# Reworked start-up of a raw Bass Winograd convolution with group norm: weight transform split between ScalarE and VectorE, per-unit first statistics, reordered loads and prologue

A Trainium2 kernel in raw Bass, reviewed for correctness before it was run.

## The reference

~~~python
import numpy as np
import jax
import jax.numpy as jnp
def _softmax(x, axis=-1):
    return jax.nn.softmax(x, axis=axis)
def _gelu(x):
    return jax.nn.gelu(x, approximate=True)
def _silu(x):
    return jax.nn.silu(x)
def _sigmoid(x):
    return jax.nn.sigmoid(x)
def _layernorm(x, axis=-1, eps=1e-5):
    m = jnp.mean(x, axis=axis, keepdims=True)
    v = jnp.var(x, axis=axis, keepdims=True)
    return (x - m) / jnp.sqrt(v + eps)
def _scatter_add(tgt, idx, src, axis=0):
    return tgt.at[idx].add(src)
def _segment_sum(src, seg, n):
    return jax.ops.segment_sum(src, seg, n)
kernel_name = 'mk_conv_preact_d1_conv_nchw192_834165'
def setup_inputs(seed: int = 0):
    np.random.seed(seed)
    _w = jnp.asarray
    def _rec_inputs():
        import jax
        import jax.numpy as jnp
        _gk = jax.random.key(seed)
        x = -0.000357 + 1 * jax.random.normal(jax.random.fold_in(_gk, 1), (32, 192, 56, 56), jnp.float32)
        return x
    x = _rec_inputs()
    def _L0_conv_setup():
        import jax, jax.numpy as jnp
        import numpy as np
        B, CIN, H, W = (32, 192, 56, 56)
        COUT, K, PAD, STRIDE = (192, 3, 1, 1)
        key = jax.random.key(seed)
        k1, k2 = jax.random.split(key, 2)
        x = jax.random.normal(k1, (B, CIN, H, W), dtype=jnp.float32)
        weight = jax.random.normal(k2, (COUT, CIN * K * K), dtype=jnp.float32) * 0.02
        bias = jnp.zeros((COUT,), dtype=jnp.float32)
        return {'x': x, 'weight': weight, 'bias': bias}
    _L0_conv_all = _L0_conv_setup()
    _L0_conv_in = {k: v for k, v in _L0_conv_all.items() if k in ('weight', 'bias', )}
    del _L0_conv_all
    return {
        "x": x,
        "L0_conv_weight": _L0_conv_in["weight"],
        "L0_conv_bias": _L0_conv_in["bias"],
    }
def reference(x, L0_conv_weight, L0_conv_bias):
    import jax
    import jax.numpy as jnp
    def _L0_conv_ref(x, weight, bias):
        import jax, jax.numpy as jnp
        import numpy as np
        B, CIN, H, W = (32, 192, 56, 56)
        COUT, K, PAD, STRIDE = (192, 3, 1, 1)
        xp = jnp.pad(x, ((0, 0), (0, 0), (PAD, PAD), (PAD, PAD)))
        Bn, C, Hp, Wp = xp.shape
        Ho = (Hp - K) // STRIDE + 1
        Wo = (Wp - K) // STRIDE + 1
        patches = jnp.stack([xp[:, :, i:i + Ho * STRIDE:STRIDE, j:j + Wo * STRIDE:STRIDE] for i in range(K) for j in range(K)], axis=2)
        cols = patches.reshape(Bn, C * K * K, Ho * Wo)
        out = jnp.einsum('bkl,ok->bol', cols, weight) + bias[None, :, None]
        return out.reshape(Bn, COUT, Ho, Wo)
    def _gn(v, G=32, eps=1e-5):
        B_, C_, H_, W_ = v.shape
        g = v.reshape(B_, G, C_ // G, H_, W_)
        m = jnp.mean(g, axis=(2, 3, 4), keepdims=True)
        s = jnp.var(g, axis=(2, 3, 4), keepdims=True)
        return ((g - m) / jnp.sqrt(s + eps)).reshape(v.shape)
    def _ln_c(v, eps=1e-6):
        m = jnp.mean(v, axis=1, keepdims=True)
        s = jnp.var(v, axis=1, keepdims=True)
        return (v - m) / jnp.sqrt(s + eps)
    def _ln_t(v, eps=1e-5):
        m = jnp.mean(v, axis=-1, keepdims=True)
        s = jnp.var(v, axis=-1, keepdims=True)
        return (v - m) / jnp.sqrt(s + eps)
    def _to_tokens(v):
        B_, C_, H_, W_ = v.shape
        return v.reshape(B_, C_, H_ * W_).transpose(0, 2, 1)
    def _from_tokens(t, like):
        B_, C_, H_, W_ = like.shape
        return t.transpose(0, 2, 1).reshape(B_, C_, H_, W_)
    x = x + _L0_conv_ref(_gn(x), L0_conv_weight, L0_conv_bias)
    return x
_drawn_inputs = setup_inputs
def setup_inputs(seed=0):
    import zlib
    import numpy as np
    out = dict(_drawn_inputs(seed))
    spreads = {'L0_conv_bias': (0.0, 0.1)}
    factors = {}
    for name, (base, spread) in spreads.items():
        noise = np.random.default_rng([zlib.crc32(name.encode()), seed]).standard_normal(out[name].shape)
        drawn = base * np.exp(spread * noise) if base else spread * noise
        out[name] = jnp.asarray(drawn.astype(out[name].dtype))
    for name, factor in factors.items():
        out[name] = (out[name] * factor).astype(out[name].dtype)
    return out
~~~

## The kernel before

This version passed the check below.

~~~python
from contextlib import ExitStack
import numpy as np
import concourse.bass as bass
from concourse import mybir
F32 = mybir.dt.float32
F16 = mybir.dt.float16
BF16 = mybir.dt.bfloat16
I32 = mybir.dt.int32
ALU = mybir.AluOpType
ACT = mybir.ActivationFunctionType
AX = mybir.AxisListType
P = 128
IMAGES, CH, H, W = 32, 192, 56, 56
REST = CH - P
GROUPS, EPS = 32, 1e-5
PER_GROUP = CH // GROUPS
KX = 3
TAPS = 3 * KX
PAIRS = IMAGES // 2
OUT = 4
POINTS = OUT + 2
TILES = (4, 4, 4, 2)
STEPS = len(TILES)
FIRST_ROW = [OUT * sum(TILES[:j]) for j in range(STEPS)]
MAXT = max(TILES)
WP = W + 2
assert OUT * sum(TILES) == H
SLOT = {1: 0, 3: 1, 2: 2, 4: 3, 0: 4, 5: 5}
BANKS = POINTS // 2
A, B, R = 0, 1, 2
V_SCALE = 32.0
U_SCALE = 2.0 ** 14
LEAST = 2.0 ** -100
EXPONENT = 0x7F800000
PROLOGUE = [(R, 0), (A, 0), (B, 0), (R, 1)]
LEAD = len(PROLOGUE)
def group_matrices():
    a = np.arange(P) // PER_GROUP
    r = (P + np.arange(P) % REST) // PER_GROUP
    image = np.arange(P) // REST
    aa = a[:, None] == a[None]
    ra = r[:, None] == a[None]
    ar = a[:, None] == r[None]
    rr = (r[:, None] == r[None]) & (image[:, None] == image[None])
    mats = [aa, ra & (image[:, None] == 0), ra & (image[:, None] == 1),
            ar & (image[None] == 0), ar & (image[None] == 1), rr]
    return (np.stack(mats, axis=1) / PER_GROUP).astype(np.float32)
AA, RA0, RA1, AR0, AR1, RR = range(6)
def preact_conv(nc, x, w_rows, w_cols, bias, matrices, identity, out):
    with ExitStack() as ctx:
        def sb(name, shape, dt=F32):
            return ctx.enter_context(nc.sbuf_tensor(name, shape, dt))
        def sem(name):
            return ctx.enter_context(nc.semaphore(name))
        xt = sb("xt", [P, 2, 3, H, W])
        norm = sb("norm", [P, 2, OUT * MAXT + 2, W])
        diff = sb("diff", [P, MAXT, OUT, W])
        quad = sb("quad", [P, MAXT, 2, W])
        v = sb("v", [P, MAXT, POINTS, W])
        va = sb("va", [P, 2, 2, 2, MAXT, POINTS, WP], F16)
        vr = sb("vr", [P, 2, MAXT, POINTS, WP], F16)
        st = sb("st", [P, 2, 2, 2, MAXT, POINTS, WP], F16)
        m13 = sb("m13", [P, 2, 2 * MAXT * W])
        sums = sb("sums", [P, 2, 2 * MAXT * W])
        difs = sb("difs", [P, 2, 2 * MAXT * W])
        part = sb("part", [P, MAXT, OUT, W])
        ua = sb("ua", [P, 2, POINTS, KX, CH], F16)
        ur = sb("ur", [P, POINTS, KX, CH], F16)
        ul = sb("ul", [P, POINTS, CH], F16)
        us = sb("us", [P, POINTS, CH], F16)
        mats = sb("mats", [P, 6, P])
        ident = sb("ident", [P, P])
        ones = sb("ones", [P, P])
        biases = sb("biases", [P, 2])
        unscale = sb("unscale", [P, 2])
        minus = sb("minus", [P, 2])
        scales = sb("scales", [P, 6, 2])
        diag = sb("diag", [P, 2, P])
        row_scale = sb("row_scale", [P, CH])
        unread = sb("unread", [P, H * W], BF16)
        total = sb("total", [P, 3])
        neg_mean = sb("neg_mean", [P, 3])
        squares = sb("squares", [P, 3])
        ch_mean = sb("ch_mean", [P, 3])
        ch_var = sb("ch_var", [P, 3])
        mean = sb("mean", [P, 3])
        dev = sb("dev", [P, 3])
        spread = sb("spread", [P, 3])
        ve = sb("ve", [P, 3])
        sd = sb("sd", [P, 3])
        r0 = sb("r0", [P, 3])
        r1 = sb("r1", [P, 3])
        rstd = sb("rstd", [P, 2, 3])
        shift = sb("shift", [P, 2, 3])
        flat = xt[:, 1, :, :, :].rearrange("p u h w -> p (u h w)")
        WIDE = TAPS * CH
        wr = [flat[:, i * WIDE:(i + 1) * WIDE] for i in (0, 1)]
        wc = [flat[:, i * WIDE:(i + 1) * WIDE].rearrange("p (i k o) -> p i k o", i=3, k=KX)
              for i in (2, 3)]
        FU = POINTS * KX * CH
        assert FU == 2 * WIDE
        u = flat[:, 0:FU].rearrange("p (s k o) -> p s k o", s=POINTS, k=KX)
        low_rest = flat[:, 4 * WIDE:4 * WIDE + FU // 2].bitcast(F16)\
            .rearrange("p (s k o) -> p s k o", s=POINTS, k=KX)
        ps = ctx.enter_context(nc.psum_tensor("ps", [P, 8, 512], F32))
        STAT = 2 * BANKS
        x_loaded = [[sem(f"x_loaded{p}{t}") for t in range(3)] for p in range(2)]
        rows_loaded = sem("rows_loaded")
        cols_loaded = sem("cols_loaded")
        const_loaded = sem("const_loaded")
        cleared = sem("cleared")
        set_dve = sem("set_dve")
        diag_ready = sem("diag_ready")
        spread_out = sem("spread_out")
        weights_ready = sem("weights_ready")
        summed = sem("summed")
        moments_in = sem("moments_in")
        moments_out = sem("moments_out")
        var_ready = sem("var_ready")
        sd_ready = sem("sd_ready")
        stat_dve = sem("stat_dve")
        rstd_ready = sem("rstd_ready")
        sp_passed = sem("sp_passed")
        edged = sem("edged")
        normed = sem("normed")
        diffed = sem("diffed")
        v_ready = sem("v_ready")
        high_ready = sem("high_ready")
        low_ready = [sem(f"low_ready{t}") for t in range(3)]
        stacked = [sem("stacked0"), sem("stacked1")]
        products = sem("products")
        m13_ready = sem("m13_ready")
        halves = sem("halves")
        combined = sem("combined")
        residual = sem("residual")
        finished = sem("finished")
        y_stored = [sem("y_stored0"), sem("y_stored1")]
        STACK_INC = 8 * 16
        UNIT_INC = [16, 16, 32]
        PAIR_STORED = STEPS * sum(UNIT_INC)
        FREE = 2
        CREDIT = 16
        def outside(j):
            return (j == 0) + (j == STEPS - 1)
        def edges_before(j, t):
            order = [(R, 0), (A, 0), (B, 0), (R, 1), (A, 1), (B, 1), (R, 2), (A, 2), (B, 2), (R, 3), (A, 3), (B, 3)]
            return sum(outside(jj) for _, jj in order[:order.index((t, j)) + 1])
        block = ctx.enter_context(nc.Block())
        @block.sync
        def _(sp):
            def load(first, par):
                for t in (A, B):
                    sp.dma_start(xt[:, par, t], x[bass.ds(first + t, 1), 0:P].rearrange("n c h w -> (n c) h w"))\
                      .then_inc(x_loaded[par][t], 16)
                for i in (0, 1):
                    sp.dma_start(xt[i * REST:(i + 1) * REST, par, R],
                                 x[bass.ds(first + i, 1), P:CH].rearrange("n c h w -> (n c) h w"))\
                      .then_inc(x_loaded[par][R], 16)
            def store(first, par, t, j):
                rows = slice(FIRST_ROW[j], FIRST_ROW[j] + OUT * TILES[j])
                if t != R:
                    sp.dma_start(out[bass.ds(first + t, 1), 0:P, rows].rearrange("n c h w -> (n c) h w"),
                                 xt[:, par, t, rows]).then_inc(y_stored[par], 16)
                else:
                    for i in (0, 1):
                        sp.dma_start(out[bass.ds(first + i, 1), P:CH, rows].rearrange("n c h w -> (n c) h w"),
                                     xt[i * REST:(i + 1) * REST, par, t, rows]).then_inc(y_stored[par], 16)
            def stack(j, sp_):
                n = TILES[j] * POINTS * WP
                for i in (0, 1):
                    mine = slice(i * REST, (i + 1) * REST)
                    high = vr[mine, 0].rearrange("p t s c -> p (t s c)")
                    low = vr[mine, 1].rearrange("p t s c -> p (t s c)")
                    s1 = st[:, sp_, i, 0].rearrange("p t s c -> p (t s c)")
                    s2 = st[:, sp_, i, 1].rearrange("p t s c -> p (t s c)")
                    sp.dma_start(s1[0:REST, 0:n], high[:, 0:n]).then_inc(stacked[sp_], 16)
                    sp.dma_start(s1[REST:P, 0:n], low[:, 0:n]).then_inc(stacked[sp_], 16)
                    sp.dma_start(s2[0:REST, 0:n], high[:, 0:n]).then_inc(stacked[sp_], 16)
                    sp.dma_start(s2[REST:P, 0:n - 1], high[:, 1:n]).then_inc(stacked[sp_], 16)
            sp.dma_start(wr[0], w_rows[0:P]).then_inc(rows_loaded, 16)
            for i in (0, 1):
                sp.dma_start(wr[1][i * REST:(i + 1) * REST], w_rows[P:CH]).then_inc(rows_loaded, 16)
            sp.dma_start(mats[:], matrices).then_inc(const_loaded, 16)
            sp.dma_start(ident[:], identity).then_inc(const_loaded, 16)
            sp.dma_start(biases[:, 0:1], bias[0:P]).then_inc(const_loaded, 16)
            for i in (0, 1):
                sp.dma_start(biases[i * REST:(i + 1) * REST, 1:2], bias[P:CH]).then_inc(const_loaded, 16)
            load(0, 0)
            sp.dma_start(wc[0], w_cols[0:P]).then_inc(cols_loaded, 16)
            for i in (0, 1):
                sp.dma_start(wc[1][i * REST:(i + 1) * REST], w_cols[P:CH]).then_inc(cols_loaded, 16)
            for par in (0, 1):
                sp.sem_inc(y_stored[par], CREDIT)
            for k in (0, 1):
                sp.wait_ge(low_ready[R], k + 1)
                stack(k, k % 2)
            sp.wait_ge(weights_ready, 1)
            def body(m, last=False):
                for par in (0, 1):
                    final = last and par == 1
                    first = 4 * m + 2 * par
                    if not final:
                        sp.wait_ge(y_stored[1 - par], PAIR_STORED * (m + par) + CREDIT)
                        sp.sem_inc(sp_passed, 1)
                        load(first + 2, 1 - par)
                    for j in range(STEPS):
                        k = 8 * m + 4 * par + j
                        for t in (A, B, R):
                            sp.wait_ge(finished, 3 * k + t + 1 + FREE)
                            sp.sem_inc(sp_passed, 1)
                            store(first, par, t, j)
                        if not (final and j >= 2):
                            sp.wait_ge(low_ready[R], k + 3)
                            sp.sem_inc(sp_passed, 1)
                            sp.wait_ge(products, 3 * BANKS * (k + 1))
                            stack((j + 2) % STEPS, j % 2)
            with sp.Fori(0, PAIRS // 2 - 1) as m:
                body(m)
            body(PAIRS // 2 - 1, last=True)
            for par in (0, 1):
                sp.wait_ge(y_stored[par], PAIR_STORED * PAIRS // 2 + CREDIT)
        @block.tensor
        def _(pe):
            def average(rnd):
                src = (ch_mean, spread)[rnd]
                terms = [(A, [(AA, A), (RA0, R)]), (B, [(AA, B), (RA1, R)]), (R, [(AR0, A), (AR1, B), (RR, R)])]
                for t, parts in terms:
                    for i, (mat, s) in enumerate(parts):
                        mm = nc.tensor.matmul(ps[:, STAT + rnd, t:t + 1], mats[:, mat], src[:, s:s + 1],
                                              start=(i == 0), stop=(i == len(parts) - 1))
                mm.then_inc(moments_out, 1)
            def bank_of_products(b, g_par, t, j):
                n, kp = TILES[j], j % 2
                images = (t,) if t != R else (0, 1)
                couts = slice(0, P) if t != R else slice(P, CH)
                for s in (2 * b, 2 * b + 1):
                    at_cols = slice((s % 2) * n * W, (s % 2 + 1) * n * W)
                    def parts(i, part, kx):
                        return va[:, kp, i, part, 0:n, s, kx:kx + W]
                    def stacks(i, which, kx):
                        return st[:, kp, i, which, 0:n, s, kx:kx + W]
                    terms = []
                    for kx in range(KX):
                        terms += [(ua[:, 0, s, kx, couts], parts, 0, kx),
                                  (ua[:, 1, s, kx, couts], parts, 0, kx),
                                  (ua[:, 0, s, kx, couts], parts, 1, kx)]
                    terms += [(ur[:, s, kx, couts], stacks, 0, kx) for kx in range(KX)]
                    terms += [(ul[:, s, couts], stacks, 0, KX - 1), (us[:, s, couts], stacks, 1, 0)]
                    for i_term, (lhs, tile_of, which, kx) in enumerate(terms):
                        for i in images:
                            at = slice(0, P) if t != R else slice(i * REST, (i + 1) * REST)
                            mm = nc.tensor.matmul(ps[at, BANKS * g_par + b, at_cols], lhs, tile_of(i, which, kx),
                                                  start=(i_term == 0), stop=(i_term == len(terms) - 1))
                mm.then_inc(products, 1)
            pe.wait_ge(const_loaded, 80)
            pe.wait_ge(cleared, 1)
            pe.wait_ge(diag_ready, 1)
            nc.tensor.matmul(ps[:, 0, 0:P], ones[:], diag[:, 0], start=True, stop=True)
            nc.tensor.matmul(ps[:, 1, 0:REST], ones[0:REST], diag[0:REST, 1, 0:REST], start=True, stop=True)\
              .then_inc(spread_out, 1)
            for rnd in (0, 1):
                pe.wait_ge(moments_in, rnd + 1)
                average(rnd)
            pe.wait_ge(weights_ready, 1)
            def body(n, last=False):
                for j in range(STEPS):
                    k = STEPS * n + j
                    for t in (A, B, R):
                        g_par = (j + t) % 2
                        if t != R:
                            pe.wait_ge(low_ready[t], k + 1)
                        if t == A:
                            pe.wait_ge(stacked[j % 2], STACK_INC * (2 * n + j // 2 + 1))
                        for b in range(BANKS):
                            rnd = {(2, B, 0): 0, (2, R, 0): 1}.get((j, t, b))
                            if rnd is not None and not last:
                                pe.wait_ge(moments_in, 2 * n + 3 + rnd)
                                average(rnd)
                            pe.wait_ge((m13_ready, halves, finished)[b], 3 * k + t + 1)
                            bank_of_products(b, g_par, t, j)
            with pe.Fori(0, PAIRS - 1) as n:
                body(n)
            body(PAIRS - 1, last=True)
        @block.scalar
        def _(act):
            SUM_STEPS = 7
            def x_flat(par, t):
                return xt[:, par, t].rearrange("p h w -> p (h w)")
            def sum_x(p, par, t, m):
                act.wait_ge(x_loaded[par][t], UNIT_INC[t] * (m + 1))
                if not (isinstance(p, int) and p == 0 and t == A):
                    act.wait_ge(summed, SUM_STEPS * p + t)
                nc.scalar.activation(unread[:], x_flat(par, t), ACT.Copy, accum_out=total[:, t:t + 1])\
                  .then_inc(summed, 1)
            def negate_means(p):
                act.wait_ge(summed, SUM_STEPS * p + 3)
                nc.scalar.mul(neg_mean[:], total[:], -1.0 / (H * W)).then_inc(summed, 1)
            def sum_squares(p, par, t):
                act.wait_ge(summed, SUM_STEPS * p + 4 + t)
                nc.scalar.activation(unread[:], x_flat(par, t), ACT.Square, bias=neg_mean[:, t:t + 1],
                                     accum_out=squares[:, t:t + 1]).then_inc(summed, 1)
            def deviation(p):
                act.wait_ge(var_ready, p + 1)
                nc.scalar.activation(sd[:], ve[:], ACT.Sqrt).then_inc(sd_ready, 1)
            def normalise(q_par, t, par, j):
                first, n = FIRST_ROW[j] - 1, OUT * TILES[j] + 2
                top, bottom = max(first, 0), min(first + n, H)
                nc.scalar.activation(norm[:, q_par, top - first:bottom - first], xt[:, par, t, top:bottom],
                                     ACT.Identity, bias=shift[:, par, t:t + 1], scale=rstd[:, par, t:t + 1])\
                  .then_inc(normed, 1)
            def high(q, t, j):
                n = TILES[j]
                act.wait_ge(v_ready, q + 1)
                to = va[:, j % 2, t, 0, 0:n] if t != R else vr[:, 0, 0:n]
                nc.scalar.copy(to[:, :, :, 1:1 + W].rearrange("p t s c -> p (t s) c"),
                               v[:, 0:n].rearrange("p t s c -> p (t s) c")).then_inc(high_ready, 1)
            for t in (A, B, R):
                sum_x(0, 0, t, 0)
            negate_means(0)
            for t in (A, B, R):
                sum_squares(0, 0, t)
            deviation(0)
            act.wait_ge(cleared, 3)
            act.wait_ge(const_loaded, 80)
            act.wait_ge(rstd_ready, 1)
            normalise(0, R, 0, 0)
            following = PROLOGUE[1:] + [(A, 1)]
            for q, (t, k) in enumerate(PROLOGUE):
                if q:
                    act.wait_ge(v_ready, q)
                nt, nk = following[q]
                normalise((q + 1) % 2, nt, 0, nk)
                if (t, k) == (R, 1):
                    act.wait_ge(stacked[0], STACK_INC)
                high(q, t, k)
            def m1_m3(k, j, t):
                n, g_par, c = TILES[j] * W, (j + t) % 2, t // 2
                act.wait_ge(products, BANKS * (3 * k + t) + 1)
                act.wait_ge(halves, 3 * k + t + 1)
                bank = ps[:, BANKS * g_par]
                nc.scalar.activation(m13[:, g_par, 0:n], bank[:, 0:n], ACT.Identity,
                                     bias=biases[:, c:c + 1], scale=unscale[:, c:c + 1])
                nc.scalar.mul(m13[:, g_par, n:2 * n], bank[:, n:2 * n], unscale[:, c:c + 1])\
                  .then_inc(m13_ready, 1)
            act.wait_ge(weights_ready, 1)
            m1_m3(0, 0, A)
            def body(m, last=False):
                for par in (0, 1):
                    final = last and par == 1
                    p, p_par = 2 * m + par + 1, 1 - par
                    for j in range(STEPS):
                        k = 8 * m + 4 * par + j
                        for t in (A, B, R):
                            if (j, t) == (2, B) and not final:
                                deviation(p)
                            ahead = {A: 1, B: 1, R: 2}[t]
                            if not (final and j + ahead >= STEPS):
                                if t == R:
                                    act.wait_ge(stacked[(j + 1) % 2],
                                                STACK_INC * (4 * m + 2 * par + (j + 1) // 2 + 1))
                                high(LEAD + 3 * k + t, t, (j + ahead) % STEPS)
                            if t != R:
                                m1_m3(k, j, t + 1)
                            elif not (final and j == STEPS - 1):
                                m1_m3(k + 1, (j + 1) % STEPS, A)
                            nt, nj = (t + 1) % 3, j + {A: 1, B: 2, R: 2}[t]
                            if (j, t) == (2, B) and not final:
                                act.wait_ge(rstd_ready, p + 1)
                            if not (final and nj >= STEPS):
                                normalise((LEAD + j + t + 1) % 2, nt, (par + nj // STEPS) % 2, nj % STEPS)
                            if final:
                                continue
                            if (j, t) == (0, B):
                                sum_x(p, p_par, A, m + par)
                            if (j, t) == (0, R):
                                sum_x(p, p_par, B, m + par)
                                sum_x(p, p_par, R, m + par)
                            if (j, t) == (1, A):
                                negate_means(p)
                                sum_squares(p, p_par, A)
                            if (j, t) == (1, B):
                                sum_squares(p, p_par, B)
                                sum_squares(p, p_par, R)
            with act.Fori(0, PAIRS // 2 - 1) as m:
                body(m)
            body(PAIRS // 2 - 1, last=True)
        @block.vector
        def _(dve):
            setup_steps = [0]
            def link(ins):
                setup_steps[0] += 1
                ins.then_inc(set_dve, 1)
                dve.wait_ge(set_dve, setup_steps[0])
            CHAIN = 13
            def link_stat(ins, p, i):
                ins.then_inc(stat_dve, 1)
                dve.wait_ge(stat_dve, CHAIN * p + i)
            def channel_moments(p):
                dve.wait_ge(summed, 7 * p + 7)
                link_stat(nc.vector.tensor_scalar(ch_mean[:], neg_mean[:], -1.0, None, ALU.mult), p, 1)
                link_stat(nc.vector.tensor_scalar(ch_var[:], squares[:], 1.0 / (H * W), None, ALU.mult), p, 2)
                dve.sem_inc(moments_in, 1)
            def group_mean(p):
                dve.wait_ge(moments_out, 2 * p + 1)
                link_stat(nc.vector.tensor_copy(mean[:], ps[:, STAT, 0:3]), p, 3)
                link_stat(nc.vector.tensor_tensor(dev[:], ch_mean[:], mean[:], ALU.subtract), p, 4)
                link_stat(nc.vector.tensor_tensor(dev[:], dev[:], dev[:], ALU.mult), p, 5)
                link_stat(nc.vector.tensor_tensor(spread[:], dev[:], ch_var[:], ALU.add), p, 6)
                dve.sem_inc(moments_in, 1)
            def group_var(p):
                dve.wait_ge(moments_out, 2 * p + 2)
                link_stat(nc.vector.tensor_scalar(ve[:], ps[:, STAT + 1, 0:3], EPS, None, ALU.add), p, 7)
                dve.sem_inc(var_ready, 1)
            def group_rstd(p, par):
                dve.wait_ge(sd_ready, p + 1)
                link_stat(nc.vector.reciprocal(r0[:], sd[:]), p, 8)
                link_stat(nc.vector.tensor_tensor(r1[:], ve[:], r0[:], ALU.mult), p, 9)
                link_stat(nc.vector.scalar_tensor_tensor(r1[:], r1[:], -0.5, r0[:], ALU.mult, ALU.mult), p, 10)
                link_stat(nc.vector.tensor_scalar(r1[:], r1[:], V_SCALE, 1.5 * V_SCALE, ALU.mult, ALU.add), p, 11)
                link_stat(nc.vector.tensor_tensor(rstd[:, par], r0[:], r1[:], ALU.mult), p, 12)
                link_stat(nc.vector.scalar_tensor_tensor(shift[:, par], mean[:], -1.0, rstd[:, par],
                                                         ALU.mult, ALU.mult), p, 13)
                dve.sem_inc(rstd_ready, 1)
            def set_edges(q_par, j):
                if j == 0:
                    nc.vector.memset(norm[:, q_par, 0], 0.0).then_inc(edged, 1)
                if j == STEPS - 1:
                    nc.vector.memset(norm[:, q_par, OUT * TILES[j] + 1], 0.0).then_inc(edged, 1)
            def differences(q, q_par, j, p, t):
                n = TILES[j]
                dve.wait_ge(normed, q + 1)
                if outside(j):
                    dve.wait_ge(edged, 6 * p + edges_before(j, t))
                g = norm[:, q_par]
                nc.vector.tensor_tensor(diff[:, 0:n].rearrange("p t i c -> p (t i c)"),
                                        g[:, 2:OUT * n + 2].rearrange("p h c -> p (h c)"),
                                        g[:, 0:OUT * n].rearrange("p h c -> p (h c)"), ALU.subtract)
                d12 = g[:, 1:1 + OUT * n].rearrange("p (t i) c -> p t (i c)", i=OUT)[:, :, 0:2 * W]
                d34 = g[:, 1:1 + OUT * n].rearrange("p (t i) c -> p t (i c)", i=OUT)[:, :, 2 * W:4 * W]
                nc.vector.scalar_tensor_tensor(quad[:, 0:n].rearrange("p t i c -> p t (i c)"), d12, -4.0, d34,
                                               ALU.mult, ALU.add).then_inc(diffed, 1)
            def transform(q, j):
                n = TILES[j]
                dve.wait_ge(diffed, q + 1)
                d01 = diff[:, 0:n, 0:2].rearrange("p t i c -> p t (i c)")
                d23 = diff[:, 0:n, 2:4].rearrange("p t i c -> p t (i c)")
                nc.vector.scalar_tensor_tensor(v[:, 0:n, 4:6].rearrange("p t i c -> p t (i c)"), d01, -4.0, d23,
                                               ALU.mult, ALU.add)
                for i, f in ((3, 2.0), (4, -2.0)):
                    nc.vector.scalar_tensor_tensor(v[:, 0:n, SLOT[i]], diff[:, 0:n, 1], f, diff[:, 0:n, 2],
                                                   ALU.mult, ALU.add)
                nc.vector.tensor_tensor(v[:, 0:n, SLOT[1]], quad[:, 0:n, 1], quad[:, 0:n, 0], ALU.add)
                nc.vector.tensor_tensor(v[:, 0:n, SLOT[2]], quad[:, 0:n, 1], quad[:, 0:n, 0], ALU.subtract)\
                  .then_inc(v_ready, 1)
            def low(q, t, j):
                n = TILES[j]
                dve.wait_ge(high_ready, q + 1)
                src = va[:, j % 2, t] if t != R else vr
                view = lambda part_: src[:, part_, 0:n, :, 1:1 + W].rearrange("p t s c -> p (t s) c")
                nc.vector.tensor_tensor(view(1), v[:, 0:n].rearrange("p t s c -> p (t s) c"), view(0),
                                        ALU.subtract).then_inc(low_ready[t], 1)
            def form_halves(k, t, g_par, j):
                n, c = 2 * TILES[j] * W, t // 2
                dve.wait_ge(m13_ready, 3 * k + t + 1 + FREE)
                dve.wait_ge(products, 3 * BANKS * k + BANKS * t + 2)
                m24 = ps[:, BANKS * g_par + 1, 0:n]
                nc.vector.scalar_tensor_tensor(sums[:, g_par, 0:n], m24, unscale[:, c:c + 1], m13[:, g_par, 0:n],
                                               ALU.mult, ALU.add)
                nc.vector.scalar_tensor_tensor(difs[:, g_par, 0:n], m24, minus[:, c:c + 1], m13[:, g_par, 0:n],
                                               ALU.mult, ALU.add).then_inc(halves, 1)
            def combine(k, t, g_par, j, rows):
                n = TILES[j]
                if rows[0] == 0:
                    dve.wait_ge(halves, 3 * k + t + 1 + FREE)
                for row in rows:
                    src, f = (sums, difs)[row % 2], 2.0 ** row
                    one, two = (src[:, g_par, i * n * W:(i + 1) * n * W].rearrange("p (t c) -> p t c", c=W)
                                for i in (0, 1))
                    ins = nc.vector.scalar_tensor_tensor(part[:, 0:n, row], two, f, one, ALU.mult, ALU.add)
                if rows[-1] == OUT - 1:
                    ins.then_inc(combined, 1)
            def add_x(k, t, par, j):
                n = TILES[j]
                dve.wait_ge(combined, 3 * k + t + 1)
                y = xt[:, par, t, FIRST_ROW[j]:FIRST_ROW[j] + OUT * n].rearrange("p h c -> p (h c)")
                nc.vector.tensor_tensor(y, part[:, 0:n].rearrange("p t i c -> p (t i c)"), y, ALU.add)\
                  .then_inc(residual, 1)
            def finish(k, t, g_par, par, j):
                n, c = TILES[j], t // 2
                dve.wait_ge(residual, 3 * k + t + 1)
                dve.wait_ge(products, 3 * BANKS * k + BANKS * t + 3)
                y = xt[:, par, t, FIRST_ROW[j]:FIRST_ROW[j] + OUT * n].rearrange("p (t i) c -> p t i c", i=OUT)
                for i, row in ((0, 0), (1, 3)):
                    m = ps[:, BANKS * g_par + 2, i * n * W:(i + 1) * n * W].rearrange("p (t c) -> p t c", c=W)
                    ins = nc.vector.scalar_tensor_tensor(y[:, :, row], m, unscale[:, c:c + 1], y[:, :, row],
                                                         ALU.mult, ALU.add)
                ins.then_inc(finished, 1)
            nc.vector.memset(ones[:], 1.0).then_inc(cleared, 1)
            for tile_ in (va[:].rearrange("p a b c t s w -> p (a b c t s) w"),
                          vr[:].rearrange("p c t s w -> p (c t s) w")):
                nc.vector.memset(tile_[:, :, 0:WP:WP - 1], 0.0).then_inc(cleared, 1)
            for banks_free in (m13_ready, halves, finished):
                dve.sem_inc(banks_free, FREE)
            dve.wait_ge(rows_loaded, 48)
            for c in (0, 1):
                nc.vector.tensor_reduce(scales[:, 0, c:c + 1], wr[c], AX.X, ALU.max).then_inc(set_dve, 1)
                nc.vector.tensor_reduce(scales[:, 1, c:c + 1], wr[c], AX.X, ALU.min).then_inc(set_dve, 1)
            setup_steps[0] = 4
            dve.wait_ge(set_dve, 4)
            link(nc.vector.scalar_tensor_tensor(scales[:, 2], scales[:, 1], -1.0, scales[:, 0],
                                                ALU.mult, ALU.max))
            link(nc.vector.tensor_scalar(scales[:, 3], scales[:, 2], LEAST, None, ALU.max))
            link(nc.vector.tensor_scalar(scales[:, 4].bitcast(I32), scales[:, 3].bitcast(I32), EXPONENT, None,
                                         ALU.bitwise_and))
            link(nc.vector.tensor_scalar(unscale[:], scales[:, 4], 1.0 / (U_SCALE * V_SCALE), None, ALU.mult))
            link(nc.vector.tensor_scalar(minus[:], unscale[:], -1.0, None, ALU.mult))
            link(nc.vector.reciprocal(scales[:, 5], unscale[:]))
            dve.wait_ge(const_loaded, 80)
            for c in (0, 1):
                link(nc.vector.tensor_scalar(diag[:, c], ident[:], scales[:, 5, c:c + 1], 1.0 / V_SCALE,
                                             ALU.mult, ALU.mult))
            dve.sem_inc(diag_ready, 1)
            dve.wait_ge(spread_out, 1)
            link(nc.vector.tensor_copy(row_scale[:, 0:P], ps[:, 0, 0:P]))
            link(nc.vector.tensor_copy(row_scale[:, P:CH], ps[:, 1, 0:REST]))
            dve.wait_ge(cols_loaded, 48)
            def weights(c):
                g = wc[c]
                for i in range(3):
                    for kx in range(KX):
                        ins = nc.vector.tensor_tensor(g[:, i, kx], g[:, i, kx], row_scale[:], ALU.mult)
                link(ins)
                g0, g1, g2 = (g[:, i].rearrange("p k o -> p (k o)") for i in range(3))
                to = {i: u[:, SLOT[i]].rearrange("p k o -> p (k o)") for i in range(POINTS)}
                nc.vector.tensor_scalar(to[0], g0, 0.25, None, ALU.mult)
                nc.vector.tensor_copy(to[5], g2)
                nc.vector.tensor_tensor(to[1], g0, g2, ALU.add)
                link(nc.vector.scalar_tensor_tensor(to[3], g2, 4.0, g0, ALU.mult, ALU.add))
                nc.vector.tensor_tensor(to[2], to[1], g1, ALU.subtract)
                link(nc.vector.scalar_tensor_tensor(to[4], g1, -2.0, to[3], ALU.mult, ALU.add))
                nc.vector.tensor_tensor(to[1], to[1], g1, ALU.add)
                link(nc.vector.scalar_tensor_tensor(to[3], g1, 2.0, to[3], ALU.mult, ALU.add))
                for i, f in ((1, -1.0 / 6), (2, -1.0 / 6), (3, 1.0 / 24), (4, 1.0 / 24)):
                    ins = nc.vector.tensor_scalar(to[i], to[i], f, None, ALU.mult)
                link(ins)
                high_, low_ = (ua[:, 0], ua[:, 1]) if c == 0 else (ur[:], low_rest)
                link(nc.vector.tensor_copy(high_, u))
                link(nc.vector.tensor_tensor(low_, u, high_, ALU.subtract))
            weights(0)
            channel_moments(0)
            group_mean(0)
            group_var(0)
            group_rstd(0, 0)
            for q_, (_, k) in enumerate(PROLOGUE[:2]):
                set_edges(q_, k)
            for q, (t, k) in enumerate(PROLOGUE):
                differences(q, q % 2, k, 0, t)
                if q == 1:
                    set_edges(0, PROLOGUE[2][1])
                transform(q, k)
                low(q, t, k)
                if q == 0:
                    weights(1)
                    for i in (0, 1):
                        mine = slice(i * REST, (i + 1) * REST)
                        link(nc.vector.tensor_copy(us[mine], low_rest[mine, :, i]))
                    link(nc.vector.tensor_copy(ul[:], low_rest[:, :, KX - 1]))
                    dve.sem_inc(weights_ready, 1)
            def body(m, last=False):
                for par in (0, 1):
                    final = last and par == 1
                    p, p_par = 2 * m + par + 1, 1 - par
                    for j in range(STEPS):
                        k = 8 * m + 4 * par + j
                        for t in (A, B, R):
                            g_par = (j + t) % 2
                            q, q_par = LEAD + 3 * k + t, (LEAD + j + t) % 2
                            ahead = {A: 1, B: 1, R: 2}[t]
                            jj = (j + ahead) % STEPS
                            of = 2 * m + par + (j + ahead) // STEPS
                            prepares = not (final and j + ahead >= STEPS)
                            form_halves(k, t, g_par, j)
                            if prepares:
                                differences(q, q_par, jj, of, t)
                            nj = j + {A: 1, B: 2, R: 2}[t]
                            if not (final and nj >= STEPS):
                                set_edges(1 - q_par, nj % STEPS)
                            if not final and (j, t) == (2, B):
                                group_var(p)
                            combine(k, t, g_par, j, (0, 1))
                            if prepares:
                                transform(q, jj)
                            combine(k, t, g_par, j, (2, 3))
                            if not final and (j, t) == (1, R):
                                channel_moments(p)
                            add_x(k, t, par, j)
                            if not final and (j, t) == (2, B):
                                group_rstd(p, p_par)
                            if prepares:
                                low(q, t, jj)
                            finish(k, t, g_par, par, j)
                            if not final and (j, t) == (2, A):
                                group_mean(p)
            with dve.Fori(0, PAIRS // 2 - 1) as m:
                body(m)
            body(PAIRS // 2 - 1, last=True)
def kernel(x, L0_conv_weight, L0_conv_bias):
    import concourse.bacc as bacc
    from concourse.bass_utils import run_bass_kernel_spmd
    weight = np.ascontiguousarray(L0_conv_weight)
    arrays = {
        "x": np.ascontiguousarray(x),
        "w_rows": weight,
        "w_cols": np.ascontiguousarray(weight.reshape(CH, CH, 3, KX).transpose(1, 2, 3, 0)),
        "bias": np.ascontiguousarray(L0_conv_bias).reshape(CH, 1),
        "matrices": group_matrices(),
        "identity": np.eye(P, dtype=np.float32),
    }
    nc = bacc.Bacc("TRN2", target_bir_lowering=False, num_devices=1)
    args = [nc.dram_tensor(name, a.shape, F32, kind="ExternalInput").ap() for name, a in arrays.items()]
    out = nc.dram_tensor("out", (IMAGES, CH, H, W), F32, kind="ExternalOutput").ap()
    preact_conv(nc, *args, out)
    r = run_bass_kernel_spmd(nc, [arrays], core_ids=[0])
    return r.results[0]["out"]
~~~

## The change

The change shortens the time before the steady loop. Constants, weights and the first images load in the order they are needed, and the first pair's statistics are taken unit by unit as each unit arrives. The weight transform is split: VectorE forms four unscaled planes per half, ScalarE scales and rounds the fp16 high parts, and VectorE takes the low parts with one fused instruction. In the prologue the next unit's row differences run while ScalarE copies the current unit's high part. In the loop, the first averaging matmuls move one bank later.

~~~diff
--- before.py
+++ after.py
@@ -96,23 +96,25 @@
         WIDE = TAPS * CH
         wr = [flat[:, i * WIDE:(i + 1) * WIDE] for i in (0, 1)]
         wc = [flat[:, i * WIDE:(i + 1) * WIDE].rearrange("p (i k o) -> p i k o", i=3, k=KX)
               for i in (2, 3)]
-        FU = POINTS * KX * CH
-        assert FU == 2 * WIDE
-        u = flat[:, 0:FU].rearrange("p (s k o) -> p s k o", s=POINTS, k=KX)
-        low_rest = flat[:, 4 * WIDE:4 * WIDE + FU // 2].bitcast(F16)\
+        PLANE = KX * CH
+        u = [flat[:, at:at + 4 * PLANE].rearrange("p (s n) -> p s n", s=4) for at in (0, 4 * WIDE)]
+        low_rest = st[:, 1].rearrange("p i a t s c -> p (i a t s c)")[:, 0:POINTS * PLANE]\
             .rearrange("p (s k o) -> p s k o", s=POINTS, k=KX)
         ps = ctx.enter_context(nc.psum_tensor("ps", [P, 8, 512], F32))
         STAT = 2 * BANKS
         x_loaded = [[sem(f"x_loaded{p}{t}") for t in range(3)] for p in range(2)]
         rows_loaded = sem("rows_loaded")
-        cols_loaded = sem("cols_loaded")
+        cols_loaded = [sem("cols_loaded0"), sem("cols_loaded1")]
+        ident_loaded = sem("ident_loaded")
         const_loaded = sem("const_loaded")
         cleared = sem("cleared")
         set_dve = sem("set_dve")
         diag_ready = sem("diag_ready")
         spread_out = sem("spread_out")
+        planes_ready = sem("planes_ready")
+        weights_high = sem("weights_high")
         weights_ready = sem("weights_ready")
         summed = sem("summed")
         moments_in = sem("moments_in")
         moments_out = sem("moments_out")
@@ -137,23 +139,35 @@
         y_stored = [sem("y_stored0"), sem("y_stored1")]
         STACK_INC = 8 * 16
         UNIT_INC = [16, 16, 32]
         PAIR_STORED = STEPS * sum(UNIT_INC)
+        SUMS, EXTRA = 7, 2
+        UPARTS = 4
         FREE = 2
         CREDIT = 16
         def outside(j):
             return (j == 0) + (j == STEPS - 1)
         def edges_before(j, t):
             order = [(R, 0), (A, 0), (B, 0), (R, 1), (A, 1), (B, 1), (R, 2), (A, 2), (B, 2), (R, 3), (A, 3), (B, 3)]
             return sum(outside(jj) for _, jj in order[:order.index((t, j)) + 1])
+        def u_parts(c):
+            high_, low_ = (ua[:, 0], ua[:, 1]) if c == 0 else (ur[:], low_rest)
+            g0, g2 = (wc[c][:, i].rearrange("p k o -> p (k o)") for i in (0, 2))
+            for slots, planes, f in ((slice(0, 4, 2), u[c][:, 0:4:2], -1.0 / 6),
+                                     (slice(1, 4, 2), u[c][:, 1:4:2], 1.0 / 24),
+                                     (SLOT[0], g0, 0.25), (SLOT[5], g2, 1.0)):
+                to = "p s k o -> p s (k o)" if isinstance(slots, slice) else "p k o -> p (k o)"
+                yield high_[:, slots].rearrange(to), low_[:, slots].rearrange(to), planes, f
         block = ctx.enter_context(nc.Block())
         @block.sync
         def _(sp):
-            def load(first, par):
-                for t in (A, B):
-                    sp.dma_start(xt[:, par, t], x[bass.ds(first + t, 1), 0:P].rearrange("n c h w -> (n c) h w"))\
-                      .then_inc(x_loaded[par][t], 16)
-                for i in (0, 1):
+            def load(first, par, units=(A, B, R)):
+                for t in units:
+                    if t != R:
+                        sp.dma_start(xt[:, par, t],
+                                     x[bass.ds(first + t, 1), 0:P].rearrange("n c h w -> (n c) h w"))\
+                          .then_inc(x_loaded[par][t], 16)
+                for i in (0, 1) if R in units else ():
                     sp.dma_start(xt[i * REST:(i + 1) * REST, par, R],
                                  x[bass.ds(first + i, 1), P:CH].rearrange("n c h w -> (n c) h w"))\
                       .then_inc(x_loaded[par][R], 16)
             def store(first, par, t, j):
@@ -179,17 +193,18 @@
                     sp.dma_start(s2[REST:P, 0:n - 1], high[:, 1:n]).then_inc(stacked[sp_], 16)
             sp.dma_start(wr[0], w_rows[0:P]).then_inc(rows_loaded, 16)
             for i in (0, 1):
                 sp.dma_start(wr[1][i * REST:(i + 1) * REST], w_rows[P:CH]).then_inc(rows_loaded, 16)
+            sp.dma_start(ident[:], identity).then_inc(ident_loaded, 16)
+            load(0, 0, (A,))
+            sp.dma_start(wc[0], w_cols[0:P]).then_inc(cols_loaded[0], 16)
+            load(0, 0, (B, R))
+            for i in (0, 1):
+                sp.dma_start(wc[1][i * REST:(i + 1) * REST], w_cols[P:CH]).then_inc(cols_loaded[1], 16)
             sp.dma_start(mats[:], matrices).then_inc(const_loaded, 16)
-            sp.dma_start(ident[:], identity).then_inc(const_loaded, 16)
             sp.dma_start(biases[:, 0:1], bias[0:P]).then_inc(const_loaded, 16)
             for i in (0, 1):
                 sp.dma_start(biases[i * REST:(i + 1) * REST, 1:2], bias[P:CH]).then_inc(const_loaded, 16)
-            load(0, 0)
-            sp.dma_start(wc[0], w_cols[0:P]).then_inc(cols_loaded, 16)
-            for i in (0, 1):
-                sp.dma_start(wc[1][i * REST:(i + 1) * REST], w_cols[P:CH]).then_inc(cols_loaded, 16)
             for par in (0, 1):
                 sp.sem_inc(y_stored[par], CREDIT)
             for k in (0, 1):
                 sp.wait_ge(low_ready[R], k + 1)
@@ -251,14 +266,14 @@
                             at = slice(0, P) if t != R else slice(i * REST, (i + 1) * REST)
                             mm = nc.tensor.matmul(ps[at, BANKS * g_par + b, at_cols], lhs, tile_of(i, which, kx),
                                                   start=(i_term == 0), stop=(i_term == len(terms) - 1))
                 mm.then_inc(products, 1)
-            pe.wait_ge(const_loaded, 80)
             pe.wait_ge(cleared, 1)
             pe.wait_ge(diag_ready, 1)
             nc.tensor.matmul(ps[:, 0, 0:P], ones[:], diag[:, 0], start=True, stop=True)
             nc.tensor.matmul(ps[:, 1, 0:REST], ones[0:REST], diag[0:REST, 1, 0:REST], start=True, stop=True)\
               .then_inc(spread_out, 1)
+            pe.wait_ge(const_loaded, 64)
             for rnd in (0, 1):
                 pe.wait_ge(moments_in, rnd + 1)
                 average(rnd)
             pe.wait_ge(weights_ready, 1)
@@ -271,9 +286,9 @@
                             pe.wait_ge(low_ready[t], k + 1)
                         if t == A:
                             pe.wait_ge(stacked[j % 2], STACK_INC * (2 * n + j // 2 + 1))
                         for b in range(BANKS):
-                            rnd = {(2, B, 0): 0, (2, R, 0): 1}.get((j, t, b))
+                            rnd = {(2, B, 1): 0, (2, R, 0): 1}.get((j, t, b))
                             if rnd is not None and not last:
                                 pe.wait_ge(moments_in, 2 * n + 3 + rnd)
                                 average(rnd)
                             pe.wait_ge((m13_ready, halves, finished)[b], 3 * k + t + 1)
@@ -282,22 +297,20 @@
                 body(n)
             body(PAIRS - 1, last=True)
         @block.scalar
         def _(act):
-            SUM_STEPS = 7
             def x_flat(par, t):
                 return xt[:, par, t].rearrange("p h w -> p (h w)")
             def sum_x(p, par, t, m):
                 act.wait_ge(x_loaded[par][t], UNIT_INC[t] * (m + 1))
-                if not (isinstance(p, int) and p == 0 and t == A):
-                    act.wait_ge(summed, SUM_STEPS * p + t)
+                act.wait_ge(summed, SUMS * p + EXTRA + t)
                 nc.scalar.activation(unread[:], x_flat(par, t), ACT.Copy, accum_out=total[:, t:t + 1])\
                   .then_inc(summed, 1)
             def negate_means(p):
-                act.wait_ge(summed, SUM_STEPS * p + 3)
+                act.wait_ge(summed, SUMS * p + EXTRA + 3)
                 nc.scalar.mul(neg_mean[:], total[:], -1.0 / (H * W)).then_inc(summed, 1)
             def sum_squares(p, par, t):
-                act.wait_ge(summed, SUM_STEPS * p + 4 + t)
+                act.wait_ge(summed, SUMS * p + EXTRA + 4 + t)
                 nc.scalar.activation(unread[:], x_flat(par, t), ACT.Square, bias=neg_mean[:, t:t + 1],
                                      accum_out=squares[:, t:t + 1]).then_inc(summed, 1)
             def deviation(p):
                 act.wait_ge(var_ready, p + 1)
@@ -313,16 +326,30 @@
                 act.wait_ge(v_ready, q + 1)
                 to = va[:, j % 2, t, 0, 0:n] if t != R else vr[:, 0, 0:n]
                 nc.scalar.copy(to[:, :, :, 1:1 + W].rearrange("p t s c -> p (t s) c"),
                                v[:, 0:n].rearrange("p t s c -> p (t s) c")).then_inc(high_ready, 1)
+            def first_statistics(t):
+                act.wait_ge(x_loaded[0][t], UNIT_INC[t])
+                if t != A:
+                    act.wait_ge(summed, 3 * t)
+                nc.scalar.activation(unread[:], x_flat(0, t), ACT.Copy, accum_out=total[:, t:t + 1])\
+                  .then_inc(summed, 1)
+                act.wait_ge(summed, 3 * t + 1)
+                nc.scalar.mul(neg_mean[:, t:t + 1], total[:, t:t + 1], -1.0 / (H * W)).then_inc(summed, 1)
+                act.wait_ge(summed, 3 * t + 2)
+                nc.scalar.activation(unread[:], x_flat(0, t), ACT.Square, bias=neg_mean[:, t:t + 1],
+                                     accum_out=squares[:, t:t + 1]).then_inc(summed, 1)
+            def weights_high_parts(c):
+                act.wait_ge(planes_ready, c + 1)
+                for high_, _, planes, f in u_parts(c):
+                    nc.scalar.mul(high_, planes, f).then_inc(weights_high, 1)
             for t in (A, B, R):
-                sum_x(0, 0, t, 0)
-            negate_means(0)
-            for t in (A, B, R):
-                sum_squares(0, 0, t)
+                first_statistics(t)
+            for c in (0, 1):
+                weights_high_parts(c)
             deviation(0)
             act.wait_ge(cleared, 3)
-            act.wait_ge(const_loaded, 80)
+            act.wait_ge(const_loaded, 64)
             act.wait_ge(rstd_ready, 1)
             normalise(0, R, 0, 0)
             following = PROLOGUE[1:] + [(A, 1)]
             for q, (t, k) in enumerate(PROLOGUE):
@@ -395,9 +422,9 @@
             def link_stat(ins, p, i):
                 ins.then_inc(stat_dve, 1)
                 dve.wait_ge(stat_dve, CHAIN * p + i)
             def channel_moments(p):
-                dve.wait_ge(summed, 7 * p + 7)
+                dve.wait_ge(summed, SUMS * (p + 1) + EXTRA)
                 link_stat(nc.vector.tensor_scalar(ch_mean[:], neg_mean[:], -1.0, None, ALU.mult), p, 1)
                 link_stat(nc.vector.tensor_scalar(ch_var[:], squares[:], 1.0 / (H * W), None, ALU.mult), p, 2)
                 dve.sem_inc(moments_in, 1)
             def group_mean(p):
@@ -514,59 +541,63 @@
                                          ALU.bitwise_and))
             link(nc.vector.tensor_scalar(unscale[:], scales[:, 4], 1.0 / (U_SCALE * V_SCALE), None, ALU.mult))
             link(nc.vector.tensor_scalar(minus[:], unscale[:], -1.0, None, ALU.mult))
             link(nc.vector.reciprocal(scales[:, 5], unscale[:]))
-            dve.wait_ge(const_loaded, 80)
+            dve.wait_ge(ident_loaded, 16)
             for c in (0, 1):
                 link(nc.vector.tensor_scalar(diag[:, c], ident[:], scales[:, 5, c:c + 1], 1.0 / V_SCALE,
                                              ALU.mult, ALU.mult))
             dve.sem_inc(diag_ready, 1)
             dve.wait_ge(spread_out, 1)
             link(nc.vector.tensor_copy(row_scale[:, 0:P], ps[:, 0, 0:P]))
             link(nc.vector.tensor_copy(row_scale[:, P:CH], ps[:, 1, 0:REST]))
-            dve.wait_ge(cols_loaded, 48)
-            def weights(c):
-                g = wc[c]
-                for i in range(3):
-                    for kx in range(KX):
-                        ins = nc.vector.tensor_tensor(g[:, i, kx], g[:, i, kx], row_scale[:], ALU.mult)
-                link(ins)
-                g0, g1, g2 = (g[:, i].rearrange("p k o -> p (k o)") for i in range(3))
-                to = {i: u[:, SLOT[i]].rearrange("p k o -> p (k o)") for i in range(POINTS)}
-                nc.vector.tensor_scalar(to[0], g0, 0.25, None, ALU.mult)
-                nc.vector.tensor_copy(to[5], g2)
+            def scale_weights(c):
+                dve.wait_ge(cols_loaded[c], 16 * (c + 1))
+                g = wc[c].rearrange("p i k o -> p (i k) o")
+                link(nc.vector.tensor_tensor(g, g, row_scale[:].unsqueeze(1).to_broadcast([P, TAPS, CH]), ALU.mult))
+            def transform_weights(c):
+                g0, g1, g2 = (wc[c][:, i].rearrange("p k o -> p (k o)") for i in range(3))
+                to = {i: u[c][:, SLOT[i]] for i in range(1, 5)}
                 nc.vector.tensor_tensor(to[1], g0, g2, ALU.add)
                 link(nc.vector.scalar_tensor_tensor(to[3], g2, 4.0, g0, ALU.mult, ALU.add))
                 nc.vector.tensor_tensor(to[2], to[1], g1, ALU.subtract)
                 link(nc.vector.scalar_tensor_tensor(to[4], g1, -2.0, to[3], ALU.mult, ALU.add))
                 nc.vector.tensor_tensor(to[1], to[1], g1, ALU.add)
                 link(nc.vector.scalar_tensor_tensor(to[3], g1, 2.0, to[3], ALU.mult, ALU.add))
-                for i, f in ((1, -1.0 / 6), (2, -1.0 / 6), (3, 1.0 / 24), (4, 1.0 / 24)):
-                    ins = nc.vector.tensor_scalar(to[i], to[i], f, None, ALU.mult)
+                dve.sem_inc(planes_ready, 1)
+            def weights_low_parts(c):
+                for n, (high_, low_, planes, f) in enumerate(u_parts(c)):
+                    dve.wait_ge(weights_high, UPARTS * c + n + 1)
+                    ins = nc.vector.scalar_tensor_tensor(low_, planes, f, high_, ALU.mult, ALU.subtract)
                 link(ins)
-                high_, low_ = (ua[:, 0], ua[:, 1]) if c == 0 else (ur[:], low_rest)
-                link(nc.vector.tensor_copy(high_, u))
-                link(nc.vector.tensor_tensor(low_, u, high_, ALU.subtract))
-            weights(0)
+            scale_weights(0)
+            transform_weights(0)
+            scale_weights(1)
             channel_moments(0)
+            transform_weights(1)
             group_mean(0)
+            weights_low_parts(0)
             group_var(0)
+            weights_low_parts(1)
+            for i in (0, 1):
+                mine = slice(i * REST, (i + 1) * REST)
+                nc.vector.tensor_copy(us[mine], low_rest[mine, :, i])
+            link(nc.vector.tensor_copy(ul[:], low_rest[:, :, KX - 1]))
+            dve.sem_inc(weights_ready, 1)
             group_rstd(0, 0)
             for q_, (_, k) in enumerate(PROLOGUE[:2]):
                 set_edges(q_, k)
             for q, (t, k) in enumerate(PROLOGUE):
-                differences(q, q % 2, k, 0, t)
-                if q == 1:
-                    set_edges(0, PROLOGUE[2][1])
+                if q == 0:
+                    differences(q, q % 2, k, 0, t)
                 transform(q, k)
+                if q + 1 < LEAD:
+                    nt, nk = PROLOGUE[q + 1]
+                    dve.wait_ge(v_ready, q + 1)
+                    if q == 0:
+                        set_edges(0, PROLOGUE[2][1])
+                    differences(q + 1, (q + 1) % 2, nk, 0, nt)
                 low(q, t, k)
-                if q == 0:
-                    weights(1)
-                    for i in (0, 1):
-                        mine = slice(i * REST, (i + 1) * REST)
-                        link(nc.vector.tensor_copy(us[mine], low_rest[mine, :, i]))
-                    link(nc.vector.tensor_copy(ul[:], low_rest[:, :, KX - 1]))
-                    dve.sem_inc(weights_ready, 1)
             def body(m, last=False):
                 for par in (0, 1):
                     final = last and par == 1
                     p, p_par = 2 * m + par + 1, 1 - par
~~~

## The check

The check is the build for the chip, then a run in the instruction-level simulator with its race detector on. The run must end, and the outputs must be finite and agree with the reference within bounds. The ways it can end:

A. it passes
B. a data race: two accesses to the same memory (SBUF, PSUM or DRAM) that nothing orders, a PSUM bank conflict among them
C. a semaphore race: a wait that different increments can meet, or an increment or clear that is not ordered with a wait and can change what the wait sees
D. deadlock or hang: instructions wait on each other for ever, whether the build finds the cycle, the simulator stops, or the run times out
E. NaN or inf turns up in an output or on the way
F. wrong values: finite, but they differ from the reference by more than the check allows
G. a read of memory that was never written or still holds another tile's data, or an access out of bounds
H. the build refuses the kernel: no space, an operand or instruction that the hardware rules do not allow, or a check of the builder such as low-precision accumulation
I. the chip stops the program with an error

## The review, before the run

**Start-up memory.** `u[0]` is flat 0..2304, over `wr`. `wr` was last read by the `tensor_reduce` calls, and `dve.wait_ge(set_dve, 4)` follows them. `u[1]` is 6912..9216 of 9408. `wc` is 3456..6912 and stays intact. `low_rest` takes 3456 of the 5568 fp16 elements of `st[:, 1]`. The first DMA into that half is `stack(1, 1)`, behind `low_ready[R] >= 2`, well after the `us`/`ul` copies. The reload of `xt[:, 1]` waits for `weights_ready`, which follows all ScalarE reads through the `weights_high` waits. Safe.

**Counts.**
- `const_loaded` receives 4 × 16 = 64, `ident_loaded` 16, `cols_loaded` 16 and 32. Each wait asks for the full total.
- `summed` reaches 9 after `first_statistics`. Pair 1 starts at 7·1+2 = 9 and ends at 16, which is what `channel_moments(1)` awaits.
- `weights_high` gives 4 per half, matching `UPARTS * c + n + 1`.
- `edged` goes 1, 2, 3 for R0, A0, B0, as `edges_before` expects.

**Deadlock.**
- ScalarE needs `planes_ready` 1 and 2, then `var_ready`. VectorE supplies both planes before `group_mean(0)`, and `group_var(0)` before `weights_low_parts(1)`. No cycle.
- In the loop, `average(0)` now follows bank 0 of (2, B). That bank needs `m13_ready >= 3k+2`, which is units up to (1, R). VectorE blocked in `group_mean` at the end of (2, A) is not needed for it.
- In the prologue, `differences(q+1)` needs `normed` q+2. ScalarE gives that before `high(q)`, needing only `v_ready >= q`.

**Numerics and shapes.** Slots 0, 2 take −1/6, slots 1, 3 take 1/24, slot 4 takes g0/4 and slot 5 takes g2, as before. The high part is one rounding of the fp32 product, and the low part subtracts it. The strided three-dimensional views match on both sides.

**Prologue hazards on VectorE.** Among the single buffers are `diff`, `quad` and `v`.
- `differences(q+1)` overwrites `diff` and `quad`, which `transform(q)` reads. The new `dve.wait_ge(v_ready, q + 1)` closes this.
- `set_edges(0, ...)` rewrites a row of `norm` that `differences(0)` read. The `diffed` wait inside `transform(0)` closes this.
- `low(q)` reads `v[:, 0:n]`, and `transform(q+1)` then overwrites `v`. Its only wait is `dve.wait_ge(diffed, q + 1)`, with q advanced by one.

In the old order, `differences(q+1)` came after `low(q)`. Waiting for its `diffed` increment therefore proved that `low(q)` had finished, since VectorE completes in order. Now that increment comes from an instruction issued before `low(q)`, so the wait can already be satisfied.

For q = 0: VectorE issues `transform(0)`, `differences(1)` (`diffed` becomes 2), `low(0)`, then `transform(1)` waiting for `diffed >= 2`. Before that write VectorE waits on neither `low_ready[R]` nor any later increment. The write of `v[:, 0:n, 4:6]` is unordered by semaphore against the read in `low(0)`. The same holds for q = 1 and 2.

ScalarE's read of `v` is covered by `high_ready` inside `low`. In the steady loop, `combine` waits on `halves` after the previous `low`, so the hole is only in the prologue.

Whether this fails depends on the detector counting a write after a read on one engine. In hardware the VectorE pipeline drains between operations, so the values would probably come out right. The code, however, guards every other such pair. The `link` on `to[4]` in `transform_weights` and the new `v_ready` wait each exist only for a write after a read. That suggests completion must be proved by a semaphore.

**Least trusted place:** `low(q, t, k)` followed by the next trip's `transform(q, k)` in the prologue, on `v`.

Chances: A 0.33, B 0.58, C 0.02, D 0.02, E 0.01, F 0.01, G 0.01, H 0.02, I 0.00.

Forecast: B

## The result

The version failed with a data race.

~~~text
RaceCondition: Single-core race (core 0)
WRITE(v) without proper synchronization with prior op READ(v) which is DVE instruction #68, but this WRITE is only synchronized with DVE instructions through #67.
Prior Instruction I-4486 : DVE TensorTensor wait:S[high_ready]>=1 out=[dt.float16@vr_set+1393:[[2784, 128], [58, 24], [1, 56]]] in=[dt.float32@v_set:[[1344, 128], [1, 1344]], dt.float16@vr_set+1:[[2784, 128], [58, 24], [1, 56]]] op=AluOpType.subtract  update:S[low_ready2]++1
Current Instruction I-4488 : DVE TensorScalarPtr wait:S[diffed]>=2 out=[dt.float32@v_set+224:[[1344, 128], [336, 4], [1, 112]]] in=[dt.float32@diff_set:[[896, 128], [224, 4], [1, 112]], -4, dt.float32@diff_set+112:[[896, 128], [224, 4], [1, 112]]] op0=AluOpType.mult reverse0=False op1=AluOpType.add reverse1=False apply_transpose=False is_tensor_scalar_addr=False is_scalar_tensor_tensor=True is_tensor_tensor_scan=False negate_second_output=False 
~~~

## The repair

A later version passed the same check. Against the failing version:

~~~diff
--- before.py
+++ after.py
@@ -589,6 +589,9 @@
             for q, (t, k) in enumerate(PROLOGUE):
                 if q == 0:
                     differences(q, q % 2, k, 0, t)
+                else:
+                    before, k_before = PROLOGUE[q - 1]
+                    dve.wait_ge(low_ready[before], k_before + 1)
                 transform(q, k)
                 if q + 1 < LEAD:
                     nt, nk = PROLOGUE[q + 1]
~~~

## Why

The fault is in the rewritten prologue loop on VectorE, where `v` is a single buffer reused on every trip. `transform(q, k)` fills it, and `low(q, t, k)` reads it back through `v[:, 0:n].rearrange("p t s c -> p (t s) c")`. The next trip's `transform` then overwrites it.

The only wait in `transform` is `dve.wait_ge(diffed, q + 1)`. That count is raised by the last instruction of `differences`.

In the passing version each trip ran `differences(q)`, `transform(q)`, `low(q)`. So `differences(q+1)` was issued after `low(q)`, and its `diffed` increment also showed that `low(q)` was done. The checker reasons this way: it says the write is synchronized "with DVE instructions through #67", so here one awaited VectorE instruction covers everything earlier on VectorE. The wait was written for `diff` and `quad`, but it protected `v` as well.

The change moves `differences(q + 1, (q + 1) % 2, nk, 0, nt)` ahead of `low(q, t, k)`. The first two trips then run in this order:

1. `differences(0)` raises `diffed` to 1.
2. `transform(0)` writes `v` and raises `v_ready` to 1.
3. `differences(1)`, after the `v_ready` wait, raises `diffed` to 2.
4. `low(0)` reads `v` and raises `low_ready[R]` to 1.
5. `transform(1)` waits for `diffed >= 2`, which step 3 satisfies, and writes `v`.

The tool message matches steps 4 and 5:

- **Prior instruction:** it waits `S[high_ready]>=1`, reads all 1344 elements of `v` (4 × 6 × 56), and writes `vr` at offset 1393. That offset is 4 × 6 × 58 + 1, the second part of `vr` from column 1. It is `low` at q = 0, unit R.
- **Current instruction:** it waits `S[diffed]>=2` and writes `v` at offset 224 = 4 × 56. That is slots 4:6, the first instruction of `transform` at q = 1.
- **The gap:** the read is DVE instruction #68 and the wait reaches only #67. This fits #67 being the last instruction of `differences(1)`, which is issued just before `low(0)`.

By the code, the same hole opens from `low(1)` to `transform(2)` and from `low(2)` to `transform(3)`. The run stopped at the first. The steady loop is not exposed, because there `form_halves` and `differences` are both issued after the previous `low`, and `transform` follows waits on their increments.

The repair adds, for every q above 0, `dve.wait_ge(low_ready[before], k_before + 1)` ahead of `transform(q, k)`. The three waits ask for `low_ready[R] >= 1`, `low_ready[A] >= 1` and `low_ready[B] >= 1`. Only `low` raises these semaphores, and at those points only the previous trip's `low` can have brought that one to 1.

The wait therefore orders the write after the very read that the tool named. It cannot block for ever on its own account, since that `low` stands earlier in the same queue. It cures the ordering, and keeps `differences(q+1)` ahead of `low(q)`. Every added line belongs to the cure.

The rest of the change is untouched by the repair and passed with it: the split weight transform, the moved load order, the per-unit statistics and the moved averaging matmuls. No run shows what values the failing version would have given.

## On a chip

Nothing shown settles it. The Trainium skill's page "VectorE: DVE Perf Modes" says a VectorE operation normally waits for the pipeline to empty, after the last input has been consumed, which would make this write-after-read harmless. The same page says an operation that is not held starts earlier, and by its model this one is not held, since its operands and those of the operation before it start at partition 0. The wrong data it reports measuring between two operations without a semaphore comes from reads after writes, so harm here is neither shown nor excluded.

## The review in hindsight

The forecast was right, and the review named the exact pair: `low(q, t, k)` followed by the next trip's `transform(q, k)`, on `v`. The deciding step was to ask where the awaited increment now comes from: "Now that increment comes from an instruction issued before `low(q)`, so the wait can already be satisfied." That compares the issue order of the increment with the issue order of the read, and it is the tool's own argument about #67 and #68.

It also settled the right doubt, whether a write after a read on one engine counts, from the kernel's habits: the `link` on `to[4]` and the new `v_ready` wait. Both do serve only such hazards.

One statement was thinner than the rest: "the VectorE pipeline drains between operations, so the values would probably come out right" leaves out that an operation which is not held may start earlier. It did not affect the verdict.

## What to carry to other kernels

When an instruction that raises a semaphore moves ahead of another on the same engine, list every buffer that the wait on that semaphore was protecting, including those it covered only because the increment came later in the queue. For each reuse of a single buffer, find the last compute reader on each engine and check that some awaited increment comes from that reader or from a later VectorE, ScalarE or TensorE datapath instruction in the same queue (on one engine, an explicit drain between the two serves too). An increment on a sequencer-only instruction other than a drain, or on a later DMA of the same queue, does not by itself prove that the earlier compute access has finished. This race detector asks for that proof even between two VectorE instructions, and for a write after a read.
